# Fused exponential for the row factors, sign and min masking, half-piece mask conversion and finer hand-overs between ScalarE, VectorE and TensorE in the attention kernel's start-up

A Trainium2 kernel in raw Bass, reviewed for correctness before it was run.

## The reference

~~~python
import numpy as np
import jax
import jax.numpy as jnp
def _softmax(x, axis=-1):
    return jax.nn.softmax(x, axis=axis)
def _gelu(x):
    return jax.nn.gelu(x, approximate=True)
def _silu(x):
    return jax.nn.silu(x)
def _sigmoid(x):
    return jax.nn.sigmoid(x)
def _layernorm(x, axis=-1, eps=1e-05):
    m = jnp.mean(x, axis=axis, keepdims=True)
    v = jnp.var(x, axis=axis, keepdims=True)
    return (x - m) / jnp.sqrt(v + eps)
def _scatter_add(tgt, idx, src, axis=0):
    return tgt.at[idx].add(src)
def _segment_sum(src, seg, n):
    return jax.ops.segment_sum(src, seg, n)
kernel_name = 'mk_adj_resnorm_d1_adj_r2_415a81'
def setup_inputs(seed: int=0):
    np.random.seed(seed)
    _w = jnp.asarray
    def _rec_inputs():
        import jax
        import jax.numpy as jnp
        _gk = jax.random.key(seed)
        x = 0.0002279 + 0.9999 * jax.random.normal(jax.random.fold_in(_gk, 1), (4096, 128), jnp.float32)
        _a = jax.random.bernoulli(jax.random.fold_in(_gk, 2), 0.00195312, (4096, 4096))
        _a = jnp.logical_or(_a, jnp.swapaxes(_a, -1, -2))
        _a = jnp.logical_or(_a, jnp.eye(4096, dtype=bool))
        adj = _a.astype(jnp.int32)
        return (x, adj)
    x, adj = _rec_inputs()
    def _L0_gnn_setup():
        import jax, jax.numpy as jnp
        import numpy as np
        N, D = (4096, 128)
        key = jax.random.key(seed)
        k1, k2, k3 = jax.random.split(key, 3)
        adj = jax.random.randint(k1, (N, N), 0, 2, dtype=jnp.int32)
        emb = jax.random.normal(k2, (N, D), dtype=jnp.float32)
        attn = jax.random.normal(k3, (2 * D, 1), dtype=jnp.float32)
        return {'adj': adj, 'emb': emb, 'attn': attn}
    _L0_gnn_all = _L0_gnn_setup()
    _L0_gnn_in = {k: v for k, v in _L0_gnn_all.items() if k in ('attn',)}
    del _L0_gnn_all
    return {'x': x, 'adj': adj, 'L0_gnn_attn': _L0_gnn_in['attn']}
def reference(x, adj, L0_gnn_attn):
    import jax
    import jax.numpy as jnp
    def _L0_gnn_ref(adj, emb, attn):
        import jax, jax.numpy as jnp
        import numpy as np
        N, D = (4096, 128)
        d = emb.shape[1]
        s_i = emb @ attn[:d]
        s_j = emb @ attn[d:]
        e = jax.nn.leaky_relu(s_i + s_j.T, negative_slope=0.2)
        neg_inf = jnp.float32(-1000000000.0)
        e = e + jnp.where(adj > 0, jnp.float32(0.0), neg_inf)
        alpha = jax.nn.softmax(e, axis=1)
        return alpha @ emb
    x = _layernorm(x + _L0_gnn_ref(adj, x, L0_gnn_attn), axis=-1)
    return x
_drawn_inputs = setup_inputs
def setup_inputs(seed=0):
    import zlib
    import numpy as np
    out = dict(_drawn_inputs(seed))
    spreads = {}
    factors = {}
    for name, (base, spread) in spreads.items():
        noise = np.random.default_rng([zlib.crc32(name.encode()), seed]).standard_normal(out[name].shape)
        drawn = base * np.exp(spread * noise) if base else spread * noise
        out[name] = jnp.asarray(drawn.astype(out[name].dtype))
    for name, factor in factors.items():
        out[name] = (out[name] * factor).astype(out[name].dtype)
    return out
~~~

## The kernel before

This version passed the check below.

Parts that the change does not touch are left out, as marked.

~~~python
import concourse.bass as bass
from concourse import mybir
from contextlib import ExitStack
def gat_kernel(nc: bass.Bass, x: bass.AP, adj: bass.AP, attn: bass.AP, out: bass.AP):
    fp32 = mybir.dt.float32
    i32 = mybir.dt.int32
    u8 = mybir.dt.uint8
    u32 = mybir.dt.uint32
    ALU = mybir.AluOpType
    ACT = mybir.ActivationFunctionType
    X = mybir.AxisListType.X
    P = 128
    N, D = x.shape
    D1 = D + 1
    PITCH = D + 2
    Q = 4
    B = 32
    K = 4
    F = N // (Q * B * K)
    QC = N // Q
    TILES = N // P
    CHUNKS = TILES
    T = 8
    STRIPES = 4
    SC = CHUNKS // STRIPES
    LOW_HALF = (0, 1)
    HIGH_HALF = (2, 3)
    BLOCKS = TILES // K
    PIECES = 4
    PC = CHUNKS // PIECES
    PF = F // PIECES
    ALL_PIECES = BLOCKS * PIECES
    RUN = QC // PIECES
    ADJ_SLOTS = 5
    PROD_SLOT = 3
    XT_SLOT = 4
    BYTE_SLOTS = 3
    MASK_SLOTS = 6
    W_SLOTS = 12
    BY_DVE = 2
    SECOND_HALF_AT = 2
    HALVED = (0, 2, 3)
    TURN_AT = 5
    RESIDUAL_AT = 13
    LAST = 8
    FINAL_GROUPS = [slice(0, 2), slice(2, 3), slice(3, 4)]
    EARLY = len(FINAL_GROUPS) - 2
    FINAL = TILES - K
    NORM_GROUPS = FINAL // K
    S_J_BY_ACT = 1
    SLOPE = 0.2
    EPS = 1e-5
    NEG_INF = -1e9
    LEAST = 1e-37
    MOST = 1e28
    BANK = 512
    RB = N // BANK
    XT_BANK = 4
    MAX_BANK = 0
    WARM_BANK = 2
    ATTN_J_BANK = 0
    ATTN_I_BANK = 1
    S_I_BANK = [3, 2, 1, 4, 5, 6, 7, 0]
    S_I_BY_PE = [0, 1, 2, 3, 4, 7, 5, 6]
    S_I_ORDER = [0, 1, 2, 7, 3, 4, 5, 6]
    X_PARTS = 2
    XC = CHUNKS // X_PARTS
    IN_FLIGHT = 2
    WARM = 14
# ... lines 70 to 73 left out
    with ExitStack() as ctx:
        def sb(name, shape, dt):
            return ctx.enter_context(nc.sbuf_tensor(name, shape, dt))
        def sem(name):
            return ctx.enter_context(nc.semaphore(name))
# ... lines 79 to 83 left out
        xj = sb("xj", [P, CHUNKS, PITCH], fp32)
        q_row = sb("q_row", [P, N], fp32)
        unused = sb("unused", [P, K, D], fp32)
        attn_row_in = sb("attn_row_in", [1, 2 * D], fp32)
        attn_iw = sb("attn_iw", [P, P], fp32)
        attn_j = sb("attn_j", [P, D], fp32)
        ident = sb("ident", [P, P], fp32)
        ones = sb("ones", [P, P], fp32)
        s_j = sb("s_j", [P, CHUNKS], fp32)
        below_max = sb("below_max", [P, CHUNKS], fp32)
        r_j = sb("r_j", [P, CHUNKS], fp32)
        d_j = sb("d_j", [P, CHUNKS], fp32)
        smax = sb("smax", [P, 2], fp32)
        rden = sb("rden", [P, T], fp32)
        total = sb("total", [P, T], fp32)
        neg_mean = sb("neg_mean", [P, T], fp32)
        square_sum = sb("square_sum", [P, T], fp32)
        variance = sb("variance", [P, T], fp32)
        half = sb("half", [P, T], fp32)
        rstd = sb("rstd", [P, T], fp32)
        half_moments = sb("half_moments", [P, T, 6], fp32)
        moments = sb("moments", [P, T, 2], fp32)
        deviations = sb("deviations", [P, T], fp32)
        offset = sb("offset", [P, T], fp32)
        sig_bias = sb("sig_bias", [P, 1], fp32)
        eps = sb("eps", [P, 1], fp32)
        worst = sb("worst", [P, T + 2], fp32)
        again = sb("again", [1, 1], i32)
        rows = adj_in[:, :, :, :, :].rearrange("p s k r c -> p s (k r c)")
        adj_rows = rows[:, 0, :]
        scores = rows[:, 1, :].bitcast(fp32)
        leaky = rows[:, 2, :].bitcast(fp32)
        turned = rows[:, 3, :].bitcast(fp32)
        spare = rows[:, 4, :].bitcast(fp32)
        prod = rows[:, PROD_SLOT, :].bitcast(fp32).rearrange("p (c d) -> p c d", d=D)
        xT = rows[:, XT_SLOT, :].bitcast(fp32)
        y = spare[:, 0:2 * D].rearrange("p (s d) -> p s d", d=D)
# ... lines 121 to 128 left out
        psum = ctx.enter_context(nc.psum_tensor("psum", [P, 8, BANK], fp32))
# ... lines 130 to 143 left out
        s_i_in_psum = sem("s_i_in_psum")
        products_ready = sem("products_ready")
        s_j_ready = sem("s_j_ready")
        s_j_by_act_ready = sem("s_j_by_act_ready")
        first_bytes_ready = sem("first_bytes_ready")
        half_bytes_ready = sem("half_bytes_ready")
        act_half_ready = sem("act_half_ready")
        half_mask_ready = sem("half_mask_ready")
        row_max_ready = sem("row_max_ready")
        max_spread = sem("max_spread")
        max_found = sem("max_found")
        below_max_ready = sem("below_max_ready")
        factors_ready = sem("factors_ready")
        s_i_ready = sem("s_i_ready")
        q_ready = sem("q_ready")
        xj_scaled = sem("xj_scaled")
        bytes_ready = sem("bytes_ready")
        mask_ready = sem("mask_ready")
        weights_ready = sem("weights_ready")
        weights_used = sem("weights_used")
        tile_summed = sem("tile_summed")
        den_ready = sem("den_ready")
        rden_ready = sem("rden_ready")
        y_ready = sem("y_ready")
        total_ready = sem("total_ready")
        mean_ready = sem("mean_ready")
# ... lines 170 to 214 left out
        def load_piece(queue, quadrants, g):
# ... lines 216 to 220 left out
            elif g == XT_SLOT:
                queue.wait_ge(s_i_in_psum, RB)
            elif ADJ_SLOTS <= g < ADJ_SLOTS + BY_DVE:
                queue.wait_ge(first_bytes_ready, g - ADJ_SLOTS + 1)
            elif g >= ADJ_SLOTS + BY_DVE:
                queue.wait_ge(bytes_ready, g - ADJ_SLOTS - BY_DVE + 1)
            for q in quadrants:
                queue.dma_start(adj_in[B * q:B * (q + 1), g % ADJ_SLOTS, :, :, :],
                                adj_v[g // PIECES, g % PIECES, q, :, :, :, :]).then_inc(adj_loaded[g % ADJ_SLOTS], 16)
        def store_last(queue, g, q, done):
            v = FINAL_GROUPS[g]
# ... lines 232 to 256 left out
                sp.dma_start(attn_col, attn[D:2 * D, :]).then_inc(inputs_again, 16)
                sp.dma_start(attn_row, attn[0:D, :].rearrange("d o -> o d").broadcast_to([P, D])).then_inc(inputs_again, 16)
                with sp.Fori(0, TILES) as t:
                    sp.wait_ge(adj_rows_free, t + 1)
                    sp.dma_start(adj_rows, adj[bass.ds(t * P, P), :]).then_inc(adj_rows_loaded, 16)
        @block.gpsimd
        def _(pool):
            nc.gpsimd.memset(ident[:], 0.0).then_inc(ident_zeroed, 1)
            pool.wait_ge(ident_zeroed, 1)
            nc.gpsimd.affine_select(out=ident[:], in_=ident[:], compare_op=ALU.not_equal, fill=1.0, base=0,
                                    pattern=[[-1, P]], channel_multiplier=1).then_inc(consts_ready, 1)
            nc.gpsimd.memset(half[:], -0.5)
            nc.gpsimd.memset(sig_bias[:], -100.0)
            nc.gpsimd.memset(eps[:], EPS)
            nc.gpsimd.memset(rden[:], 0.0)
            nc.gpsimd.memset(worst[:], 0.0).then_inc(worst_ready, 1)
            for g in range(NORM_GROUPS):
                pool.wait_ge(total_ready, g + 1)
                nc.gpsimd.tensor_scalar(neg_mean[:, 0:K], total[:, 0:K], -1.0 / D, 0.0, ALU.mult, ALU.add).then_inc(mean_ready, 1)
                pool.wait_ge(squares_ready, g + 1)
                nc.gpsimd.tensor_scalar(variance[:, 0:K], square_sum[:, 0:K], 1.0 / D, EPS, ALU.mult, ALU.add).then_inc(variance_ready, 1)
                pool.wait_ge(variance_ready, g + 1)
                nc.gpsimd.tensor_tensor(rstd[:, 0:K], variance[:, 0:K], half[:, 0:K], ALU.pow).then_inc(rstd_ready, 1)
                pool.wait_ge(rstd_ready, g + 1)
                nc.gpsimd.tensor_tensor(offset[:, 0:K], neg_mean[:, 0:K], rstd[:, 0:K], ALU.mult).then_inc(offset_ready, 1)
                pool.wait_ge(out_ready, g + 1)
                for q in range(Q):
                    pool.dma_start(out_v[g, q, :, :],
                                   x_raw[B * q:B * (q + 1), g * K:(g + 1) * K, :].rearrange("b k d -> b (k d)")).then_inc(stored, 16)
            for g, v in enumerate(FINAL_GROUPS[:EARLY]):
                pool.wait_ge(moments_ready, v.stop)
                nc.gpsimd.tensor_scalar(variance[:, v], moments[:, v, 1], 1.0, EPS,
                                        ALU.mult, ALU.add)
                nc.gpsimd.tensor_scalar(neg_mean[:, v], moments[:, v, 0], -1.0, 0.0,
                                        ALU.mult, ALU.add).then_inc(variance_ready, 1)
                pool.wait_ge(variance_ready, NORM_GROUPS + g + 1)
                nc.gpsimd.tensor_tensor(rstd[:, v], variance[:, v], half[:, v], ALU.pow).then_inc(rstd_ready, 1)
                pool.wait_ge(rstd_ready, NORM_GROUPS + g + 1)
                nc.gpsimd.tensor_tensor(offset[:, v], neg_mean[:, v], rstd[:, v], ALU.mult).then_inc(offset_ready, 1)
            for g in range(EARLY):
                pool.wait_ge(early_out_ready, g + 1)
# ... lines 298 to 301 left out
        def _(act):
# ... lines 303 to 305 left out
            for m in range(RB):
                act.wait_ge(xT_in_psum, m + 1)
                nc.scalar.copy(xT[:, m * BANK:(m + 1) * BANK], banks[XT_BANK + m % 4][:, :]).then_inc(xT_ready, 1)
                if m == 3:
                    load_piece(act, HIGH_HALF, 1)
                    act.wait_ge(products_ready, 2)
                    for s in range(SC):
                        c = S_J_BY_ACT * SC + s
                        last = nc.scalar.activation(prod[:, c, :], prod[:, c, :], ACT.Identity, accum_out=s_j[:, c:c + 1])
                    last.then_inc(s_j_by_act_ready, 1)
            act.wait_ge(below_max_ready, 1)
            nc.scalar.activation(d_j[:], below_max[:], ACT.Exp, scale=SLOPE).then_inc(factors_ready, 1)
            nc.scalar.activation(r_j[:], below_max[:], ACT.Exp, scale=1 - SLOPE)
            nc.scalar.activation(xj[:, :, D], below_max[:], ACT.Exp, scale=SLOPE)
            def s_i_piece(rb):
                act.wait_ge(s_i_in_psum, S_I_BY_PE.index(rb) + 1)
                nc.scalar.activation(q_row[:, rb * BANK:(rb + 1) * BANK], banks[S_I_BANK[rb]][:, :],
                                     ACT.Relu, bias=smax[:, 1:2]).then_inc(s_i_ready, 1)
            def q_factors(first, stop):
                act.wait_ge(s_i_ready, stop)
                nc.scalar.activation(q_row[:, first * BANK:stop * BANK], q_row[:, first * BANK:stop * BANK], ACT.Exp,
                                     scale=SLOPE - 1).then_inc(q_ready, stop - first)
            def scale_xj(st):
                for c in range(st * SC, (st + 1) * SC):
                    last = nc.scalar.activation(xj[:, c, 0:D], x_raw[:, c, :], ACT.Copy, scale=d_j[:, c:c + 1])
                last.then_inc(xj_scaled, 1)
            def to_bytes(g):
                act.wait_ge(adj_loaded[g % ADJ_SLOTS], 16 * Q * (g // ADJ_SLOTS + 1))
                if g >= BYTE_SLOTS:
                    act.wait_ge(mask_ready, g - BYTE_SLOTS + 1)
                if g in HALVED:
                    for f in range(PF):
                        part = slice(f * P, (f + 1) * P)
                        half_bytes = nc.scalar.activation(mask_bytes[:, g % BYTE_SLOTS, :, :, part],
                                                          adj_in[:, g % ADJ_SLOTS, :, :, part],
                                                          ACT.Sigmoid, bias=sig_bias[:], scale=200.0)
                        half_bytes.then_inc(act_half_ready if f == 0 else bytes_ready, 1)
                else:
                    nc.scalar.activation(mask_bytes[:, g % BYTE_SLOTS, :, :, :], adj_in[:, g % ADJ_SLOTS, :, :, :],
                                         ACT.Sigmoid, bias=sig_bias[:], scale=200.0).then_inc(bytes_ready, 1)
                if g + IN_FLIGHT < ALL_PIECES:
                    load_piece(act, HIGH_HALF, g + IN_FLIGHT)
            def sum_rows(g):
                act.wait_ge(y_ready, g * K + K)
                for k in range(K):
                    last = nc.scalar.activation(tile(g * K + k), tile(g * K + k), ACT.Identity, accum_out=total[:, k:k + 1])
                last.then_inc(total_ready, 1)
            def sum_squares(g):
                act.wait_ge(mean_ready, g + 1)
                for k in range(K):
                    last = nc.scalar.activation(unused[:, k, :], tile(g * K + k), ACT.Square, bias=neg_mean[:, k:k + 1],
                                                accum_out=square_sum[:, k:k + 1])
                last.then_inc(squares_ready, 1)
            def normalise(g):
                act.wait_ge(offset_ready, g + 1)
                for k in range(K):
                    last = nc.scalar.activation(tile(g * K + k), tile(g * K + k), ACT.Identity, bias=offset[:, k:k + 1],
                                                scale=rstd[:, k:k + 1])
                last.then_inc(out_ready, 1)
            act.wait_ge(worst_ready, 1)
            s_i_piece(0)
            q_factors(0, 1)
            load_piece(act, HIGH_HALF, 2)
            for rb in S_I_ORDER[1:4]:
                s_i_piece(rb)
            scale_xj(0)
            for rb in S_I_ORDER[4:]:
                s_i_piece(rb)
            q_factors(1, RB)
            load_piece(act, HIGH_HALF, 3)
            scale_xj(1)
            for g in range(BY_DVE, ALL_PIECES):
                to_bytes(g)
                if g < BY_DVE + 2:
                    scale_xj(g)
                if g % PIECES == PIECES - 1 and g > PIECES:
                    sum_rows(g // PIECES - 1)
                    sum_squares(g // PIECES - 1)
                if g % PIECES == 0 and g > PIECES:
                    normalise(g // PIECES - 2)
            normalise(NORM_GROUPS - 1)
            act.wait_ge(consts_ready, 1)
            nc.scalar.activation(deviations[:, 0:1], eps[:], ACT.Sqrt).then_inc(last_deviation_ready, 1)
            act.wait_ge(last_deviation_ready, 1)
            def last_normalise(g):
                v = FINAL_GROUPS[g]
                act.wait_ge(offset_ready, NORM_GROUPS + g + 1)
                for t in range(v.start, v.stop):
                    last = nc.scalar.activation(tile(FINAL + t), tile(FINAL + t), ACT.Identity,
                                                bias=offset[:, t:t + 1], scale=rstd[:, t:t + 1])
                last.then_inc(early_out_ready, 1)
            def last_deviations(g):
                v = FINAL_GROUPS[g]
                act.wait_ge(moments_ready, v.stop)
                nc.scalar.activation(deviations[:, v], moments[:, v, 1], ACT.Sqrt, bias=eps[:]).then_inc(last_deviation_ready, 1)
            for g in range(EARLY - 1):
                last_normalise(g)
# ... lines 403 to 411 left out
            with act.If(act.value_load(again[0:1, 0:1], min_val=0, max_val=1) > 0):
                for m in range(TILES // 4):
                    act.wait_ge(x_turned, m + 1)
                    nc.scalar.copy(turned[:, m * BANK:(m + 1) * BANK], banks[m % 4][:, :]).then_inc(x_turned_ready, 1)
                for rb in range(RB):
                    act.wait_ge(s_j_in_psum, rb + 1)
                    nc.scalar.copy(s_j_row[:, rb * BANK:(rb + 1) * BANK], banks[rb][:, :]).then_inc(s_j_row_ready, 1)
                with act.Fori(0, TILES) as t:
                    act.wait_ge(scores_ready, t + 1)
                    nc.scalar.activation(scores, scores, ACT.Exp, bias=neg_max[:, 1:2],
                                         accum_out=den[:, 0:1]).then_inc(probs_ready, 1)
                    for m in range(CHUNKS // 4):
                        act.wait_ge(probs_turned, t * (CHUNKS // 4) + (m + 1))
                        nc.scalar.copy(turned[:, m * BANK:(m + 1) * BANK], banks[m % 4][:, :]).then_inc(turned_ready, 1)
                    act.wait_ge(mean_again, t + 1)
                    nc.scalar.activation(unused[:, 0, :], y[:, 0, :], ACT.Square, bias=neg_mean[:, 0:1],
                                         accum_out=square_sum[:, 0:1]).then_inc(squares_again, 1)
                    act.wait_ge(squares_again, t + 1)
                    nc.scalar.activation(deviation[:, 0:1], square_sum[:, 0:1], ACT.Sqrt, bias=eps[:],
                                         scale=1.0 / D).then_inc(deviation_ready, 1)
                    act.wait_ge(scale_ready, t + 1)
                    nc.scalar.activation(y[:, 1, :], y[:, 0, :], ACT.Identity, bias=offset[:, 0:1],
                                         scale=deviation[:, 1:2]).then_inc(row_out_ready, 1)
                    act.wait_ge(row_out_ready, t + 1)
                    act.dma_start(out[bass.ds(t * P, P), :], y[:, 1, :]).then_inc(row_stored, 16)
                    act.wait_ge(row_stored, 16 * t + 16)
        @block.vector
        def _(dve):
            def sum_products(st):
                c = slice(st * SC, (st + 1) * SC)
                dve.wait_ge(products_ready, st + 1)
                nc.vector.reduce_sum(s_j[:, c], prod[:, c, :], X).then_inc(s_j_ready, 1)
            def product_of(st):
                c = slice(st * SC, (st + 1) * SC)
                nc.vector.tensor_tensor(prod[:, c, :], x_raw[:, c, :], attn_j[:].unsqueeze(1).broadcast_to([P, SC, D]),
                                        ALU.mult).then_inc(products_ready, 1)
            nc.vector.memset(ones[:], 1.0).then_inc(ones_ready, 1)
            dve.wait_ge(attn_j_in_psum, 1)
            nc.vector.tensor_copy(attn_j[:], banks[ATTN_J_BANK][:, 0:D]).then_inc(attn_j_ready, 1)
            dve.wait_ge(attn_i_in_psum, 1)
            nc.vector.tensor_copy(attn_iw[:], banks[ATTN_I_BANK][:, 0:P]).then_inc(attn_wide, 1)
            dve.wait_ge(attn_j_ready, 1)
            dve.wait_ge(x_loaded[0], 16 * Q)
# ... lines 455 to 457 left out
            dve.wait_ge(x_loaded[1], 16 * Q)
            product_of(2)
            product_of(3)
            sum_products(2)
            sum_products(3)
            dve.wait_ge(s_j_ready, STRIPES - 1)
            dve.wait_ge(s_j_by_act_ready, 1)
            nc.vector.reduce_max(smax[:, 0:1], s_j[:], X).then_inc(row_max_ready, 1)
            dve.wait_ge(max_spread, 1)
            nc.vector.reduce_max(smax[:, 1:2], banks[MAX_BANK][:, 0:P], X).then_inc(max_found, 1)
            dve.wait_ge(max_found, 1)
            nc.vector.tensor_scalar(below_max[:], s_j[:], smax[:, 1:2], None, ALU.subtract).then_inc(below_max_ready, 1)
            def turn(g):
                if g >= MASK_SLOTS:
                    dve.wait_ge(weights_ready, (g - MASK_SLOTS + 1) * PC)
                if g < BY_DVE:
                    dve.wait_ge(first_bytes_ready, g + 1)
                else:
                    dve.wait_ge(bytes_ready, g - BY_DVE + 1)
                src = mask_bytes[:, g % BYTE_SLOTS, :, :, :].bitcast(u32).rearrange("p k r (f w) -> p (k r) f w", w=B)
                dst = mask_t[:, g % MASK_SLOTS, :, :, :].rearrange("p f i k -> p f (i k)").bitcast(u32)
                nc.vector.transpose(dst.rearrange("p f (r a) -> p r f a", a=B), src).then_inc(mask_ready, 1)
            def first_to_bytes(g):
                dve.wait_ge(adj_loaded[g], 16 * Q)
                nc.vector.tensor_scalar(mask_bytes[:, g, :, :, :], adj_in[:, g, :, :, :], 0.0, None,
                                        ALU.is_gt).then_inc(first_bytes_ready, 1)
            def turn_half(g, f):
                part = slice(f * P, (f + 1) * P)
                src = mask_bytes[:, g % BYTE_SLOTS, :, :, part].bitcast(u32).rearrange("p k r w -> p (k r) w")
                dst = mask_t[:, g % MASK_SLOTS, f, :, :].rearrange("p i k -> p (i k)").bitcast(u32)
                nc.vector.transpose(dst.rearrange("p (r a) -> p r a", a=B), src).then_inc(mask_ready if f else half_mask_ready, 1)
            def first_part(f):
                part = slice(f * P, (f + 1) * P)
# ... lines 491 to 503 left out
            def denominators(n, g):
# ... lines 505 to 507 left out
                else:
                    dve.wait_ge(weights_used, (n + 1) * CHUNKS)
                bank = (n * K + v.start) % 8
                nc.vector.tensor_scalar(rden[:, v], psum[:, bank:bank + v.stop - v.start, D], LEAST, None,
                                        ALU.max).then_inc(den_ready, 1)
            def invert(n, g):
                v = group_of(n)[g]
                dve.wait_ge(den_ready, n + g + 1)
                nc.vector.reciprocal(rden[:, v], rden[:, v]).then_inc(rden_ready, 1)
            def add_x(n, g):
                v = group_of(n)[g]
                dve.wait_ge(rden_ready, n + g + 1)
                for t in range(v.start, v.stop):
                    nc.vector.scalar_tensor_tensor(tile(n * K + t), banks[(n * K + t) % 8][:, 0:D], rden[:, t:t + 1],
                                                   tile(n * K + t), ALU.mult, ALU.add).then_inc(y_ready, 1)
            def largest_inverse(n):
                dve.wait_ge(rden_ready, n + len(group_of(n)))
                dve.wait_ge(worst_ready, n + 1)
                nc.vector.tensor_tensor(worst[:, 0:T], worst[:, 0:T], rden[:], ALU.max).then_inc(worst_ready, 1)
            def residual(n):
                dve.wait_ge(worst_ready, 1)
# ... lines 529 to 541 left out
            def last_normalise(g):
# ... lines 543 to 546 left out
                for t in range(v.start, v.stop):
                    last = nc.vector.tensor_scalar(tile(FINAL + t), tile(FINAL + t), moments[:, t, 0:1], rstd[:, t:t + 1],
                                                   ALU.subtract, ALU.mult)
                last.then_inc(last_out_ready, 1)
            def final_residual(n):
                for g in range(len(FINAL_GROUPS) + 1):
# ... lines 553 to 557 left out
                    else:
                        largest_inverse(n)
                        dve.wait_ge(worst_ready, n + 2)
                        nc.vector.reduce_max(worst[:, T:T + 1], worst[:, 0:T], X).then_inc(worst_found, 1)
                    if g > EARLY:
                        last_normalise(g - 1)
            def weigh(n, c):
                if n * CHUNKS + c >= W_SLOTS:
                    dve.wait_ge(weights_used, n * CHUNKS + c - W_SLOTS + 1)
                nc.vector.scalar_tensor_tensor(
                    weights[:, slot_of(n, c), :], q_row[:, n * BANK:(n + 1) * BANK], r_j[:, c:c + 1],
                    mask_t[:, (n * PIECES + c // PC) % MASK_SLOTS, c // K % PF, :, c % K],
                    ALU.max, ALU.mult).then_inc(weights_ready, 1)
            for n in range(BLOCKS):
                dve.wait_ge(q_ready, 1 if n == 0 else RB)
                for c in range(CHUNKS):
                    g = n * PIECES + c // PC
                    if c % PC == 0 and g in HALVED:
                        dve.wait_ge(half_mask_ready, HALVED.index(g) + 1)
                    elif c % PC == 0 or c % PC == K and g in HALVED:
                        dve.wait_ge(mask_ready, g + 1)
                    weigh(n, c)
                    if n > 0 and c == RESIDUAL_AT:
                        residual(n - 1)
                    if c % PC == SECOND_HALF_AT and g in HALVED:
                        if g == 0:
                            first_part(1)
                        else:
                            dve.wait_ge(bytes_ready, g - BY_DVE + 1)
                            turn_half(g, 1)
                    if c % PC == TURN_AT and g + 1 < ALL_PIECES:
                        if g + 1 < BY_DVE:
                            first_to_bytes(g + 1)
                        if g + 1 in HALVED:
                            dve.wait_ge(act_half_ready, HALVED.index(g + 1))
                            turn_half(g + 1, 0)
                        else:
                            turn(g + 1)
            final_residual(BLOCKS - 1)
            dve.wait_ge(worst_turned, 1)
            nc.vector.reduce_max(worst[0:1, T + 1:T + 2], banks[0][0:1, 0:P], X).then_inc(worst_found, 1)
            dve.wait_ge(worst_found, 2)
            nc.vector.tensor_scalar(again[:], worst[0:1, T + 1:T + 2], MOST, None, ALU.is_gt).then_inc(again_ready, 1)
            dve.wait_ge(again_ready, 1)
            with dve.If(dve.value_load(again[0:1, 0:1], min_val=0, max_val=1) > 0):
                dve.wait_ge(inputs_again, 48)
                nc.vector.tensor_scalar(attn_iw[:], ones[:], attn_col, None, ALU.mult).then_inc(wide_again, 1)
                nc.vector.tensor_tensor(leaky.rearrange("p (t d) -> p t d", t=TILES), xi[:],
                                        attn_row.unsqueeze(1).broadcast_to([P, TILES, D]),
                                        ALU.mult).then_inc(s_i_products, 1)
                dve.wait_ge(s_i_products, 1)
                nc.vector.reduce_sum(s_i, leaky.rearrange("p (t d) -> p t d", t=TILES), X).then_inc(adj_rows_free, 1)
                dve.wait_ge(adj_rows_free, 1)
                dve.wait_ge(s_j_row_ready, RB)
                with dve.Fori(0, TILES) as t:
                    nc.vector.tensor_scalar(scores, s_j_row[:], s_i[:, bass.ds(t, 1)], None, ALU.add).then_inc(score_step, 1)
                    dve.wait_ge(score_step, t * 4 + 1)
                    nc.vector.scalar_tensor_tensor(leaky, scores, SLOPE, scores, ALU.mult, ALU.max).then_inc(score_step, 1)
                    dve.wait_ge(score_step, t * 4 + 2)
                    dve.wait_ge(adj_rows_loaded, 16 * t + 16)
                    nc.vector.tensor_scalar(scores, adj_rows, 0.0, NEG_INF, ALU.is_le, ALU.mult).then_inc(adj_rows_free, 1)
                    dve.wait_ge(adj_rows_free, t + 2)
                    nc.vector.tensor_tensor(scores, scores, leaky, ALU.add).then_inc(score_step, 1)
# ... lines 621 to 632 left out
                    dve.wait_ge(row_step, t * 4 + 3)
                    nc.vector.tensor_scalar(neg_mean[:, 0:1], total[:, 0:1], -1.0 / D, None, ALU.mult).then_inc(mean_again, 1)
                    dve.wait_ge(deviation_ready, t + 1)
                    nc.vector.reciprocal(deviation[:, 1:2], deviation[:, 0:1]).then_inc(row_step, 1)
                    dve.wait_ge(row_step, t * 4 + 4)
                    nc.vector.tensor_tensor(offset[:, 0:1], neg_mean[:, 0:1], deviation[:, 1:2],
                                            ALU.mult).then_inc(scale_ready, 1)
                    dve.wait_ge(row_stored, 16 * t + 16)
        @block.tensor
        def _(pe):
            pe.wait_ge(consts_ready, 1)
            for _ in range(WARM):
                nc.tensor.transpose(banks[WARM_BANK][:, 0:P], ident[:], ident[:])
            pe.wait_ge(ones_ready, 1)
            pe.wait_ge(attn_loaded, 16)
            nc.tensor.matmul(banks[ATTN_J_BANK][:, 0:D], ones[0:1, :], attn_row_in[:, D:2 * D],
                             start=True, stop=True).then_inc(attn_j_in_psum, 1)
            nc.tensor.matmul(banks[ATTN_I_BANK][:, 0:P], attn_row_in[:, 0:D], ones[0:1, :],
                             start=True, stop=True).then_inc(attn_i_in_psum, 1)
            def turn_x(m):
                if m % K == 0:
                    pe.wait_ge(x_loaded[m // K], 16 * Q)
                if m >= 4:
                    pe.wait_ge(xT_ready, m - 3)
                for k in range(K):
                    last = nc.tensor.transpose(banks[XT_BANK + m % 4][:, k * P:(k + 1) * P], x_raw[:, m * K + k, :], ident[:])
                last.then_inc(xT_in_psum, 1)
            def s_i_piece(rb):
                pe.wait_ge(attn_wide, 1)
                bank = S_I_BANK[rb]
                pe.wait_ge(xT_ready, max(rb + 1, bank + 1 if bank >= XT_BANK else 0))
                if bank == MAX_BANK:
                    pe.wait_ge(max_found, 1)
                nc.tensor.matmul(banks[bank][:, :], attn_iw[:], xT[:, rb * BANK:(rb + 1) * BANK],
                                 start=True, stop=True).then_inc(s_i_in_psum, 1)
            for m in range(RB):
                turn_x(m)
                if m >= 4:
                    s_i_piece(m - 4)
            pe.wait_ge(row_max_ready, 1)
            nc.tensor.matmul(banks[MAX_BANK][:, 0:P], smax[:, 0:1].broadcast_to([P, P]), ident[:],
                             start=True, stop=True).then_inc(max_spread, 1)
            for rb in S_I_BY_PE[4:]:
                s_i_piece(rb)
            def product(n, c, t):
                return nc.tensor.matmul(banks[(n * K + t) % 8][:, 0:D1], weights[:, slot_of(n, c), t * P:(t + 1) * P],
                                        xj[:, c, 0:D1], start=(c == 0), stop=(c == CHUNKS - 1))
            for n in range(BLOCKS):
                last_chunks = LAST if n == BLOCKS - 1 else 0
                for c in range(CHUNKS - last_chunks):
                    if n == 0 and c % PC == 0:
                        pe.wait_ge(xj_scaled, c // PC + 1)
                    pe.wait_ge(weights_ready, n * CHUNKS + c + 1)
                    if c == 0:
                        if n == 0:
                            pe.wait_ge(s_i_ready, 4)
                        elif n == 1:
                            pe.wait_ge(s_i_ready, RB)
                        else:
                            pe.wait_ge(y_ready, (n - 1) * K)
                    for t in range(K):
                        last = product(n, c, t)
                    last.then_inc(weights_used, 1)
            for t in range(K):
                for c in range(CHUNKS - LAST, CHUNKS):
                    if t == 0:
                        pe.wait_ge(weights_ready, (BLOCKS - 1) * CHUNKS + c + 1)
                    last = product(BLOCKS - 1, c, t)
                    if t == K - 1:
                        last.then_inc(weights_used, 1)
                if t < K - 1:
                    last.then_inc(tile_summed, 1)
            pe.wait_ge(worst_found, 1)
            nc.tensor.transpose(banks[0][0:1, 0:P], worst[:, T:T + 1], ident[:]).then_inc(worst_turned, 1)
            pe.wait_ge(again_ready, 1)
            with pe.If(pe.value_load(again[0:1, 0:1], min_val=0, max_val=1) > 0):
                pe.wait_ge(inputs_again, 48)
                for m in range(TILES // 4):
                    if m >= 4:
                        pe.wait_ge(x_turned_ready, m - 3)
                    for k in range(4):
                        last = nc.tensor.transpose(banks[m % 4][:, k * P:(k + 1) * P], xi[:, m * 4 + k, :], ident[:])
                    last.then_inc(x_turned, 1)
                pe.wait_ge(x_turned_ready, TILES // 4)
                pe.wait_ge(wide_again, 1)
                for rb in range(RB):
                    nc.tensor.matmul(banks[rb][:, :], attn_iw[:], turned[:, rb * BANK:(rb + 1) * BANK],
                                     start=True, stop=True).then_inc(s_j_in_psum, 1)
                pe.wait_ge(s_j_row_ready, RB)
                with pe.Fori(0, TILES) as t:
                    pe.wait_ge(probs_ready, t + 1)
                    for m in range(CHUNKS // 4):
                        if m >= 4:
                            pe.wait_ge(turned_ready, t * (CHUNKS // 4) + (m - 3))
                        for k in range(4):
                            c = m * 4 + k
                            last = nc.tensor.transpose(banks[m % 4][:, k * P:(k + 1) * P],
                                                       scores[:, c * P:(c + 1) * P], ident[:])
                        last.then_inc(probs_turned, 1)
                    pe.wait_ge(turned_ready, t * (CHUNKS // 4) + CHUNKS // 4)
                    for c in range(CHUNKS):
                        last = nc.tensor.matmul(banks[4][:, 0:D], turned[:, c * P:(c + 1) * P], xi[:, c, :],
                                                start=(c == 0), stop=(c == CHUNKS - 1))
                    last.then_inc(sum_ready, 1)
_INS = ['x', 'adj', 'L0_gnn_attn']
def kernel(**inputs):
# ... lines 739 to 744 left out
    for name in _INS:
        a = _np.ascontiguousarray(inputs[name])
        arrays[f"in_{name}_dram"] = a
        args.append(nc.dram_tensor(f"in_{name}_dram", a.shape, _mybir.dt.from_np(a.dtype), kind="ExternalInput").ap())
    args.append(nc.dram_tensor("out_0_dram", (4096, 128), _mybir.dt.float32, kind="ExternalOutput").ap())
# ... lines 750 to 753 left out
~~~

## The change

The change shortens the start of the kernel. ScalarE now produces each row factor in one pass straight from PSUM, as `Exp` with bias `smax[:, 2:3]` and scale `SLOPE - 1`. The old `Relu` clamp moves into the weight instruction, where `ALU.min` against a 0/1 mask both masks and caps at 1. Mask bytes come from `Sign` instead of a saturated `Sigmoid`, the first five pieces are converted and transposed in halves, and VectorE converts only piece 0. `xj_scaled` now counts single chunks and `q_ready` single row blocks, so TensorE and VectorE can begin earlier.

~~~diff
--- before.py
+++ after.py
@@ -36,11 +36,11 @@
     XT_SLOT = 4
     BYTE_SLOTS = 3
     MASK_SLOTS = 6
     W_SLOTS = 12
-    BY_DVE = 2
-    SECOND_HALF_AT = 2
-    HALVED = (0, 2, 3)
+    BY_DVE = 1
+    SECOND_HALF_AT = 3
+    HALVED = (0, 1, 2, 3, 4)
     TURN_AT = 5
     RESIDUAL_AT = 13
     LAST = 8
     FINAL_GROUPS = [slice(0, 2), slice(2, 3), slice(3, 4)]
@@ -92,9 +92,9 @@
         s_j = sb("s_j", [P, CHUNKS], fp32)
         below_max = sb("below_max", [P, CHUNKS], fp32)
         r_j = sb("r_j", [P, CHUNKS], fp32)
         d_j = sb("d_j", [P, CHUNKS], fp32)
-        smax = sb("smax", [P, 2], fp32)
+        smax = sb("smax", [P, 3], fp32)
         rden = sb("rden", [P, T], fp32)
         total = sb("total", [P, T], fp32)
         neg_mean = sb("neg_mean", [P, T], fp32)
         square_sum = sb("square_sum", [P, T], fp32)
@@ -104,9 +104,8 @@
         half_moments = sb("half_moments", [P, T, 6], fp32)
         moments = sb("moments", [P, T, 2], fp32)
         deviations = sb("deviations", [P, T], fp32)
         offset = sb("offset", [P, T], fp32)
-        sig_bias = sb("sig_bias", [P, 1], fp32)
         eps = sb("eps", [P, 1], fp32)
         worst = sb("worst", [P, T + 2], fp32)
         again = sb("again", [1, 1], i32)
         rows = adj_in[:, :, :, :, :].rearrange("p s k r c -> p s (k r c)")
@@ -152,10 +151,10 @@
         row_max_ready = sem("row_max_ready")
         max_spread = sem("max_spread")
         max_found = sem("max_found")
         below_max_ready = sem("below_max_ready")
+        max_scaled = sem("max_scaled")
         factors_ready = sem("factors_ready")
-        s_i_ready = sem("s_i_ready")
         q_ready = sem("q_ready")
         xj_scaled = sem("xj_scaled")
         bytes_ready = sem("bytes_ready")
         mask_ready = sem("mask_ready")
@@ -265,9 +264,8 @@
             pool.wait_ge(ident_zeroed, 1)
             nc.gpsimd.affine_select(out=ident[:], in_=ident[:], compare_op=ALU.not_equal, fill=1.0, base=0,
                                     pattern=[[-1, P]], channel_multiplier=1).then_inc(consts_ready, 1)
             nc.gpsimd.memset(half[:], -0.5)
-            nc.gpsimd.memset(sig_bias[:], -100.0)
             nc.gpsimd.memset(eps[:], EPS)
             nc.gpsimd.memset(rden[:], 0.0)
             nc.gpsimd.memset(worst[:], 0.0).then_inc(worst_ready, 1)
             for g in range(NORM_GROUPS):
@@ -316,36 +314,27 @@
             act.wait_ge(below_max_ready, 1)
             nc.scalar.activation(d_j[:], below_max[:], ACT.Exp, scale=SLOPE).then_inc(factors_ready, 1)
             nc.scalar.activation(r_j[:], below_max[:], ACT.Exp, scale=1 - SLOPE)
             nc.scalar.activation(xj[:, :, D], below_max[:], ACT.Exp, scale=SLOPE)
-            def s_i_piece(rb):
+            def q_piece(rb):
                 act.wait_ge(s_i_in_psum, S_I_BY_PE.index(rb) + 1)
-                nc.scalar.activation(q_row[:, rb * BANK:(rb + 1) * BANK], banks[S_I_BANK[rb]][:, :],
-                                     ACT.Relu, bias=smax[:, 1:2]).then_inc(s_i_ready, 1)
-            def q_factors(first, stop):
-                act.wait_ge(s_i_ready, stop)
-                nc.scalar.activation(q_row[:, first * BANK:stop * BANK], q_row[:, first * BANK:stop * BANK], ACT.Exp,
-                                     scale=SLOPE - 1).then_inc(q_ready, stop - first)
-            def scale_xj(st):
-                for c in range(st * SC, (st + 1) * SC):
-                    last = nc.scalar.activation(xj[:, c, 0:D], x_raw[:, c, :], ACT.Copy, scale=d_j[:, c:c + 1])
-                last.then_inc(xj_scaled, 1)
-            def to_bytes(g):
+                nc.scalar.activation(q_row[:, rb * BANK:(rb + 1) * BANK], banks[S_I_BANK[rb]][:, :], ACT.Exp,
+                                     bias=smax[:, 2:3], scale=SLOPE - 1).then_inc(q_ready, 1)
+            def scale_xj(first, stop):
+                for c in range(first, stop):
+                    nc.scalar.activation(xj[:, c, 0:D], x_raw[:, c, :], ACT.Copy, scale=d_j[:, c:c + 1]).then_inc(xj_scaled, 1)
+            def bytes_may_go(g):
                 act.wait_ge(adj_loaded[g % ADJ_SLOTS], 16 * Q * (g // ADJ_SLOTS + 1))
                 if g >= BYTE_SLOTS:
                     act.wait_ge(mask_ready, g - BYTE_SLOTS + 1)
-                if g in HALVED:
-                    for f in range(PF):
-                        part = slice(f * P, (f + 1) * P)
-                        half_bytes = nc.scalar.activation(mask_bytes[:, g % BYTE_SLOTS, :, :, part],
-                                                          adj_in[:, g % ADJ_SLOTS, :, :, part],
-                                                          ACT.Sigmoid, bias=sig_bias[:], scale=200.0)
-                        half_bytes.then_inc(act_half_ready if f == 0 else bytes_ready, 1)
-                else:
-                    nc.scalar.activation(mask_bytes[:, g % BYTE_SLOTS, :, :, :], adj_in[:, g % ADJ_SLOTS, :, :, :],
-                                         ACT.Sigmoid, bias=sig_bias[:], scale=200.0).then_inc(bytes_ready, 1)
-                if g + IN_FLIGHT < ALL_PIECES:
-                    load_piece(act, HIGH_HALF, g + IN_FLIGHT)
+            def half_to_bytes(g, f):
+                part = slice(f * P, (f + 1) * P)
+                half_bytes = nc.scalar.activation(mask_bytes[:, g % BYTE_SLOTS, :, :, part],
+                                                  adj_in[:, g % ADJ_SLOTS, :, :, part], ACT.Sign)
+                half_bytes.then_inc(act_half_ready if f == 0 else bytes_ready, 1)
+            def to_bytes(g):
+                nc.scalar.activation(mask_bytes[:, g % BYTE_SLOTS, :, :, :], adj_in[:, g % ADJ_SLOTS, :, :, :],
+                                     ACT.Sign).then_inc(bytes_ready, 1)
             def sum_rows(g):
                 act.wait_ge(y_ready, g * K + K)
                 for k in range(K):
                     last = nc.scalar.activation(tile(g * K + k), tile(g * K + k), ACT.Identity, accum_out=total[:, k:k + 1])
@@ -362,23 +351,39 @@
                     last = nc.scalar.activation(tile(g * K + k), tile(g * K + k), ACT.Identity, bias=offset[:, k:k + 1],
                                                 scale=rstd[:, k:k + 1])
                 last.then_inc(out_ready, 1)
             act.wait_ge(worst_ready, 1)
-            s_i_piece(0)
-            q_factors(0, 1)
-            load_piece(act, HIGH_HALF, 2)
-            for rb in S_I_ORDER[1:4]:
-                s_i_piece(rb)
-            scale_xj(0)
-            for rb in S_I_ORDER[4:]:
-                s_i_piece(rb)
-            q_factors(1, RB)
-            load_piece(act, HIGH_HALF, 3)
-            scale_xj(1)
+            act.wait_ge(max_scaled, 1)
+            q_piece(0)
+            load_piece(act, HIGH_HALF[0:1], 2)
+            scale_xj(0, 1)
+            q_piece(S_I_ORDER[1])
+            load_piece(act, HIGH_HALF[1:2], 2)
+            q_piece(S_I_ORDER[2])
+            q_piece(S_I_ORDER[3])
+            scale_xj(1, K)
             for g in range(BY_DVE, ALL_PIECES):
-                to_bytes(g)
-                if g < BY_DVE + 2:
-                    scale_xj(g)
+                bytes_may_go(g)
+                if g in HALVED:
+                    half_to_bytes(g, 0)
+                    load_piece(act, HIGH_HALF, g + IN_FLIGHT)
+                    if g < PIECES:
+                        scale_xj(g * PC - K, g * PC)
+                    half_to_bytes(g, 1)
+                    if g < PIECES:
+                        scale_xj(g * PC, g * PC + K)
+                else:
+                    to_bytes(g)
+                    if g + IN_FLIGHT < ALL_PIECES:
+                        load_piece(act, HIGH_HALF, g + IN_FLIGHT)
+                if g == PIECES - 2:
+                    q_piece(S_I_ORDER[4])
+                    q_piece(S_I_ORDER[5])
+                elif g == PIECES - 1:
+                    scale_xj(CHUNKS - K, CHUNKS)
+                elif g == PIECES:
+                    q_piece(S_I_ORDER[6])
+                    q_piece(S_I_ORDER[7])
                 if g % PIECES == PIECES - 1 and g > PIECES:
                     sum_rows(g // PIECES - 1)
                     sum_squares(g // PIECES - 1)
                 if g % PIECES == 0 and g > PIECES:
@@ -466,8 +471,9 @@
             dve.wait_ge(max_spread, 1)
             nc.vector.reduce_max(smax[:, 1:2], banks[MAX_BANK][:, 0:P], X).then_inc(max_found, 1)
             dve.wait_ge(max_found, 1)
             nc.vector.tensor_scalar(below_max[:], s_j[:], smax[:, 1:2], None, ALU.subtract).then_inc(below_max_ready, 1)
+            nc.vector.tensor_scalar(smax[:, 2:3], smax[:, 1:2], SLOPE - 1, None, ALU.mult).then_inc(max_scaled, 1)
             def turn(g):
                 if g >= MASK_SLOTS:
                     dve.wait_ge(weights_ready, (g - MASK_SLOTS + 1) * PC)
                 if g < BY_DVE:
@@ -566,11 +572,11 @@
                     dve.wait_ge(weights_used, n * CHUNKS + c - W_SLOTS + 1)
                 nc.vector.scalar_tensor_tensor(
                     weights[:, slot_of(n, c), :], q_row[:, n * BANK:(n + 1) * BANK], r_j[:, c:c + 1],
                     mask_t[:, (n * PIECES + c // PC) % MASK_SLOTS, c // K % PF, :, c % K],
-                    ALU.max, ALU.mult).then_inc(weights_ready, 1)
+                    ALU.max, ALU.min).then_inc(weights_ready, 1)
             for n in range(BLOCKS):
-                dve.wait_ge(q_ready, 1 if n == 0 else RB)
+                dve.wait_ge(q_ready, S_I_ORDER.index(n) + 1)
                 for c in range(CHUNKS):
                     g = n * PIECES + c // PC
                     if c % PC == 0 and g in HALVED:
                         dve.wait_ge(half_mask_ready, HALVED.index(g) + 1)
@@ -679,19 +685,19 @@
                                         xj[:, c, 0:D1], start=(c == 0), stop=(c == CHUNKS - 1))
             for n in range(BLOCKS):
                 last_chunks = LAST if n == BLOCKS - 1 else 0
                 for c in range(CHUNKS - last_chunks):
-                    if n == 0 and c % PC == 0:
-                        pe.wait_ge(xj_scaled, c // PC + 1)
+                    if n == 0:
+                        pe.wait_ge(xj_scaled, c + 1)
                     pe.wait_ge(weights_ready, n * CHUNKS + c + 1)
                     if c == 0:
-                        if n == 0:
-                            pe.wait_ge(s_i_ready, 4)
-                        elif n == 1:
-                            pe.wait_ge(s_i_ready, RB)
-                        else:
+                        if n == 1:
+                            pe.wait_ge(q_ready, RB)
+                        elif n > 1:
                             pe.wait_ge(y_ready, (n - 1) * K)
-                    for t in range(K):
+                    for t in reversed(range(K)) if n == 0 and c == 0 else range(K):
+                        if n == 0 and c == 0:
+                            pe.wait_ge(q_ready, K - t)
                         last = product(n, c, t)
                     last.then_inc(weights_used, 1)
             for t in range(K):
                 for c in range(CHUNKS - LAST, CHUNKS):
~~~

## The check

The check is the build for the chip, then a run in the instruction-level simulator with its race detector on. The run must end, and the outputs must be finite and agree with the reference within bounds. The ways it can end:

A. it passes
B. a data race: two accesses to the same memory (SBUF, PSUM or DRAM) that nothing orders, a PSUM bank conflict among them
C. a semaphore race: a wait that different increments can meet, or an increment or clear that is not ordered with a wait and can change what the wait sees
D. deadlock or hang: instructions wait on each other for ever, whether the build finds the cycle, the simulator stops, or the run times out
E. NaN or inf turns up in an output or on the way
F. wrong values: finite, but they differ from the reference by more than the check allows
G. a read of memory that was never written or still holds another tile's data, or an access out of bounds
H. the build refuses the kernel: no space, an operand or instruction that the hardware rules do not allow, or a check of the builder such as low-precision accumulation
I. the chip stops the program with an error

## The review, before the run

**Numerics.** The old weight was `max(exp(-0.8*relu(s_i+smax)), r_j) * mask`. The new one is `min(max(exp(-0.8*(s_i+smax)), r_j), mask)`. `r_j` never exceeds 1, so a mask of 1 gives the same value and a mask of 0 gives 0. `Sign` of an adjacency value of 0 or 1 is exactly 0 or 1. `s_i` has a standard deviation near 11, so the unclamped exponential is far from overflow.

**Half pieces.** `act_half_ready` rises once for each of pieces 1 to 4, and the waits are `HALVED.index(g + 1)` = 1 to 4. `half_mask_ready` reaches 5, and the waits are 1 to 5. `bytes_ready` reaches g after piece g, which matches `g - BY_DVE + 1`. The second half is turned after chunk 3, before chunk 4 waits on `mask_ready`.

**Adjacency slots.** Piece 5 waits on `first_bytes_ready` 1. Piece 6 waits on `bytes_ready` 1, which is piece 1 in the same slot. Piece 4 overwrites `xT` only after all eight `s_i_in_psum` increments.

**PSUM.** Pieces 0, 1, 2, 7 sit in banks 3, 2, 1, 0. The reversed first chunk waits for `q_ready` 1, 2, 3, 4 at t = 3, 2, 1, 0, which matches. Block 1 uses banks 4 to 7 and waits for `RB`.

**Row factors.** VectorE waits `S_I_ORDER.index(n) + 1`, which matches the order of the ACT calls. `r_j` is covered too, since it precedes `q_piece(0)` on ACT. `smax[:, 2:3]` is ordered by `max_scaled`.

**Chunk counts.** `scale_xj` covers 0, 1–3, 4–11, 12–19, 20–27 and 28–31. That is 32 increments in order against the wait `c + 1`.

**Deadlock.** ACT at piece 4 needs `mask_ready` 2, which VectorE gives at chunk 11, inside the first 12 weight slots. Piece 5 needs chunk 19, hence `weights_used` 8, and chunks 0 to 7 are scaled by the end of piece 1. No cycle was found.

**Least trusted: `d_j` on ACT.** It is written by `nc.scalar.activation(d_j[:], below_max[:], ACT.Exp, scale=SLOPE).then_inc(factors_ready, 1)`. It is read by ACT itself as `scale=d_j[:, c:c + 1]` in `scale_xj`.

Program order on one engine does not make such a read safe. The Trainium skill's page "VectorE: DVE Perf Modes" reports a ScalarE accumulator output read stale as the next operation's `scale` without a semaphore. The kernel follows this rule elsewhere: VectorE waits on its own `max_found`, `den_ready` and `mask_ready`. It even waits on its own `weights_ready` before rewriting a mask slot many instructions later.

In the old code `q_factors(0, 1)` ran `act.wait_ge(s_i_ready, stop)` before the first `scale_xj`. `s_i_ready` was ACT's own increment, issued after `d_j`, so it also ordered the factors.

The change deletes that wait. The waits now visible between the write and `scale_xj(0, 1)` are `worst_ready` (GpSimd), `max_scaled` (VectorE, not dependent on the factors) and `s_i_in_psum` (TensorE, not dependent on them either). Chunks 1 to 3 add only later `s_i_in_psum` counts. The first later wait that reaches back to ACT's own progress is `mask_ready` at piece 3, after chunks 0 to 19 have been scaled.

No visible line waits on `factors_ready`. Only a hidden wait inside `load_piece(act, HIGH_HALF[0:1], 2)` could close the gap. Otherwise the race detector should report the read of `d_j` against its write.

Chances: A 25, B 60, C 3, D 4, E 1, F 3, G 1, H 3, I 0.

Forecast: B

## The result

The version failed with a data race.

~~~text
RaceCondition: Single-core race (core 0)
READ(d_j) without proper synchronization with prior op WRITE(d_j) which is Activation instruction #25, but this READ is only synchronized with Activation instructions through #21.
Prior Instruction I-373 : ACT Activation wait:S[below_max_ready]>=1 out=[dt.float32@d_j_set:[[32, 128], [1, 32]]] in=[dt.float32@below_max_set:[[32, 128], [1, 32]], 0, 0.2, 0] func=ActivationFunctionType.Exp  update:S[factors_ready]++1
Current Instruction I-382 : ACT Activation out=[dt.float32@xj_set:[[4160, 128], [1, 128]]] in=[dt.float32@x_raw_set:[[4096, 128], [1, 128]], 0, dt.float32@d_j_set:[[32, 128], [1, 1]], 0] func=ActivationFunctionType.Copy  update:S[xj_scaled]++1
~~~

## The repair

A later version passed the same check. Against the failing version:

~~~diff
--- before.py
+++ after.py
@@ -349,18 +349,19 @@
                 act.wait_ge(offset_ready, g + 1)
                 for k in range(K):
                     last = nc.scalar.activation(tile(g * K + k), tile(g * K + k), ACT.Identity, bias=offset[:, k:k + 1],
                                                 scale=rstd[:, k:k + 1])
                 last.then_inc(out_ready, 1)
             act.wait_ge(worst_ready, 1)
             act.wait_ge(max_scaled, 1)
             q_piece(0)
             load_piece(act, HIGH_HALF[0:1], 2)
+            act.wait_ge(factors_ready, 1)
             scale_xj(0, 1)
             q_piece(S_I_ORDER[1])
             load_piece(act, HIGH_HALF[1:2], 2)
             q_piece(S_I_ORDER[2])
             q_piece(S_I_ORDER[3])
             scale_xj(1, K)
             for g in range(BY_DVE, ALL_PIECES):
                 bytes_may_go(g)
                 if g in HALVED:
~~~

## Why

**The fault.** ScalarE writes `d_j` and later reads it back as a per-partition scale, and in the failing version nothing waits for the write before the first read. The write is

`nc.scalar.activation(d_j[:], below_max[:], ACT.Exp, scale=SLOPE).then_inc(factors_ready, 1)`

and the read is `scale=d_j[:, c:c + 1]` in `scale_xj`. Both run on ScalarE. The message shows that the check does not take program order within one engine as proof that the earlier write has finished.

**What ordered it before.** The old sequence was `s_i_piece(0)`, `q_factors(0, 1)`, then later `scale_xj(0)`. `q_factors` began with `act.wait_ge(s_i_ready, stop)`. ScalarE's own Relu raised `s_i_ready`, and that Relu comes after the `d_j` write in ScalarE's stream. The wait was there for `q_row`, but it also covered `d_j`. Replacing the Relu and Exp passes with the single Exp of `q_piece` removed the intermediate value, and the wait went with it. `factors_ready` was raised in both versions, and no printed line of either waits on it.

**How the message arises.** Between the write (I-373) and the first `scale_xj` the printed waits are `worst_ready`, `max_scaled` and `s_i_in_psum`. None follows from the `d_j` write. They do reach some of ScalarE's earlier work. On TensorE, `s_i_piece(3)` uses bank 4 and so waits `xT_ready` ≥ 5. It stands ahead of the matmul that raises `max_spread`, which leads through VectorE to `max_scaled`. The fifth `xT` copy is therefore known to be finished.

The tool's numbers fit this. Take the fifth copy as #21. Three more copies make 24, and `d_j` is #25. This count is an inference: lines 303 to 305 are left out, and the tool does not spell out its numbering.

**The repair.** Its only line is `act.wait_ge(factors_ready, 1)`, placed directly before `scale_xj(0, 1)`. The `d_j` activation itself raises `factors_ready`, so the wait names exactly the missing completion. Every later `scale_xj` follows that wait in ScalarE's stream and is covered as well. This cures the order and does not merely quiet the check. It adds no cycle, because the write stands earlier in the same stream and depends on nothing after it.

The rest of the change (`Sign`, `ALU.min`, the half pieces, the new counts of `xj_scaled` and `q_ready`) stays as it was in the version that passed. Those parts are not the cause.

**Not settled.** The message prints no element offset, so it does not state the chunk. That it is chunk 0 is inferred: chunk 0 is the first `scale_xj` in the code, and before chunk 1 the wait in `q_piece(7)` already reaches the eighth `xT` copy, past the fifth. Whether the failing run would have given right numbers is not shown.

## On a chip

Whether it would do harm is not settled. The Trainium skill's page "VectorE: DVE Perf Modes" reports a ScalarE accumulator output read stale as the next operation's `scale` with no semaphore, so the class of hazard is real. Here, though, `d_j` is an ordinary output and three printed activations (`r_j`, the last column of `xj`, and `q_piece(0)`) lie between write and read, which may be enough in practice, but nothing shown guarantees it for ScalarE.

## The review in hindsight

The forecast of B was right, and the review named the buffer, the write, the read and the lost wait. The deciding step was to ask what `act.wait_ge(s_i_ready, stop)` had been ordering besides `q_row`, and then to check each remaining wait for a dependence on the factors. It also noticed that no visible line waits on `factors_ready`, which is where the repair went.

One sentence was loose: "The first later wait that reaches back to ACT's own progress is `mask_ready` at piece 3". Earlier waits do reach ScalarE's own work, through `xT_ready`. `max_scaled` covers the fifth `xT` copy, which fits the tool's #21. `q_piece(7)`, through `s_i_in_psum` ≥ 6 and `s_i_piece(7)`, covers the eighth, still just short of `d_j`. The claim that mattered, that none of them depends on the factors, was correct.

## What to carry to other kernels

When two operations are fused and the wait between them is deleted, list everything that wait ordered, not only the value that passed between the two. A wait by an engine on a semaphore that one of its own compute instructions raises on completion can also be what orders the compute instructions ahead of that one (not DMAs the engine issued, which finish on their own), so small per-partition operands such as a scale or bias may depend on it unseen. A semaphore that is raised and never waited on is worth a look, since it may mark an order that holds only through some other wait.
